# A change to a kernel

A Trainium2 kernel in raw Bass. Each change is traced through the code before it is run; then its result is given, and at the end why.

## The inputs

From the reference program:

~~~python
kernel_name = 'mk_decoder_preln_d1_seqx_r8_6cd3f8'
~~~

The reference program's inputs, by name, type and shape:

~~~text
x: float32 [8, 128, 256]
ctx_2048: float32 [8, 128, 256]
L0_attn_Wq: float32 [256, 256]
L0_attn_bq: float32 [256]
L0_attn_Wk: float32 [256, 64]
L0_attn_bk: float32 [64]
L0_attn_Wv: float32 [256, 64]
L0_attn_bv: float32 [64]
L0_attn_Wo: float32 [256, 256]
L0_attn_bo: float32 [256]
L0_ffn_gate_w: float32 [16, 256]
L0_ffn_sgate_w: float32 [1, 256]
L0_ffn_w13: float32 [16, 352, 256]
L0_ffn_w2: float32 [16, 256, 176]
L0_ffn_shared_gate_up_w: float32 [1408, 256]
L0_ffn_shared_down_w: float32 [256, 704]
~~~

## The kernel

This version passes the check below. Parts that the changes do not touch are left out, as marked.

~~~python
from contextlib import ExitStack
import numpy as np
import concourse.bass as bass
from concourse import mybir
F32 = mybir.dt.float32
F32R = mybir.dt.float32r
BF16 = mybir.dt.bfloat16
U32 = mybir.dt.uint32
U16 = mybir.dt.uint16
ALU = mybir.AluOpType
ACT = mybir.ActivationFunctionType
AX = mybir.AxisListType
B, T, D = 8, 128, 256
NH, DH, NG = 16, 16, 4
# ... lines 15 to 20 stand in the diff
TOPK = 4
NE, HE, HS = 16, 176, 704
HID = NE * HE + HS
NC = -(-HID // 128)
RING = 4
PARTS = 3
NCO = NE + 1
HALF = 512
NHALF = B * T // HALF
HB = B // NHALF
WROW = KC * 256 + D
SCALE = DH ** -0.5
EPS = 1e-5
MASKED = -1e30
WARM = (11, 2, 10, 3)
def decoder_layer(nc, x_in, ctx_in, wqkv_in, bqkv_in, wo_in, bo_in, rope_in, masks_in, gate_in,
                  chunks_in, select_in, ident_in, iota_in, out):
    ctx = ExitStack()
    with ctx:
        def sb(name, shape, dt=F32):
            return ctx.enter_context(nc.sbuf_tensor(name, shape, dt))
        def bank(name, dt=F32):
            return ctx.enter_context(nc.psum_tensor(name, [128, 2048 // mybir.dt.size(dt)], dt))
        def sem(name):
            return ctx.enter_context(nc.semaphore(name))
        ident = sb("ident", [128, 128])
# ... lines 47 to 51 left out
        wo = sb("wo", [128, KC, D])
        bo = sb("bo", [128, D])
        gate = sb("gate", [128, KC, NCO + 1])
        gate_h = sb("gate_h", [128, KC, NCO + 1], F32R)
        gate_l = sb("gate_l", [128, KC, NCO + 1], F32R)
# ... lines 57 to 70 stand in the diff
        xt1 = sb("xt1", [128, KC, 128])
# ... lines 72 to 86 stand in the diff
        values_t = sb("values_t", [128, BLK, 128])
        inv = sb("inv", [128, NH])
        attn = sb("attn", [128, D])
        attn_t = sb("attn_t", [128, KC, 128])
        values_tc = sb("values_tc", [128, BLK, 128])
# ... lines 92 to 94 left out
        mv2 = sb("mv2", [128, 2, 2])
        ve2 = sb("ve2", [128, 2])
        rstd2 = sb("rstd2", [128, 2])
# ... lines 98 to 120 left out
        gu = sb("gu", [128, 2, HALF])
        hid = sb("hid", [128, 2, HALF])
# ... lines 123 to 129 stand in the diff
        ps_g, ps_u, ps_c, ps_y, ps_t = [pb[0], pb[1]], [pb[2], pb[3]], pb[4], [pb[5], pb[6]], pb[7]
        x_first = sem("x_first")
# ... lines 132 to 140 left out
        pads_ready = sem("pads_ready")
# ... lines 142 to 146 left out
        rstd1_ready = sem("rstd1_ready")
# ... lines 148 to 152 left out
        qkv_psum = sem("qkv_psum")
        qkv_ready = sem("qkv_ready")
# ... lines 155 to 161 stand in the diff
        max_ready = [sem("max_ready_s"), sem("max_ready_c")]
        probs_ready = [sem("probs_ready_s"), sem("probs_ready_c")]
        probs_t_psum = [sem("probs_t_psum_s"), sem("probs_t_psum_c")]
        probs_t_ready = [[sem("probs_t_ready_s0"), sem("probs_t_ready_s1")],
                         [sem("probs_t_ready_c0"), sem("probs_t_ready_c1")]]
        values_psum = [sem("values_psum_s"), sem("values_psum_c")]
        values_taken = [sem("values_taken_s"), sem("values_taken_c")]
# ... lines 169 to 172 left out
        attn_t_ready = sem("attn_t_ready")
        wo_psum = sem("wo_psum")
        x2_ready = sem("x2_ready")
        stat_ready = [sem("stat_ready_s"), sem("stat_ready_c")]
        mv_ready = [sem("mv_ready_s"), sem("mv_ready_c")]
# ... lines 178 to 184 stand in the diff
        qtc_ready = sem("qtc_ready")
        x3_ready = sem("x3_ready")
# ... lines 187 to 213 left out
        y_stored = sem("y_stored")
        block = ctx.enter_context(nc.Block())
        SELF, CROSS = 0, 1
        def store(sp, half, pair):
# ... lines 218 to 224 stand in the diff
            sp.dma_start(wqkv[:, :, :], wqkv_in.rearrange("(k p) n -> p k n", p=128)).then_inc(wqkv_loaded, 16)
            sp.dma_start(rope[:, :, :], rope_in).then_inc(rope_loaded, 16)
            sp.dma_start(x[:, 2:B, :], x_in[2:B].rearrange("b p d -> p b d")).then_inc(x_rest, 16)
            sp.dma_start(ctx_sb[:, :, :], ctx_in.rearrange("b p d -> p b d")).then_inc(ctx_loaded, 16)
            sp.dma_start(gate[:, :, :], gate_in.rearrange("(k p) n -> p k n", p=128)).then_inc(gate_loaded, 16)
            sp.dma_start(iota[:, :], iota_in.partition_broadcast(128)).then_inc(gate_loaded, 16)
            def load_chunk(n, c, r):
                if not isinstance(n, int) or n >= RING:
                    sp.wait_ge(wl_ready, n - RING + 1)
                    sp.wait_ge(co_psum, n - RING + 1)
                sp.dma_start(w_raw[:, r, :], chunks_in[bass.ds(c, 1)].rearrange("c p n -> p (c n)")).then_inc(w_loaded[r], 16)
                sp.dma_start(sel[:, r, :].bitcast(U16), select_in[bass.ds(c, 1)].rearrange("c p n -> p (c n)")).then_inc(w_loaded[r], 16)
# ... lines 237 to 242 left out
            for half in range(NHALF):
                for pair in range(2):
                    store(sp, half, pair)
            sp.wait_ge(y_stored, 16 * NHALF * 2)
# ... lines 247 to 262 stand in the diff
            pool.tensor_copy(ident_b[:, :], ident[:, :]).then_inc(ident_b_ready, 1)
            pool.wait_ge(var1_ready, 2)
            pool.tensor_tensor(rstd1[:, 2:B], ve1[:, 2:B], expo[:, 2:B], ALU.pow).then_inc(rstd1_ready, 1)
# ... lines 266 to 268 left out
            for b in range(B):
                ins = pool.tensor_tensor(x2[:, b, :], x[:, b, :], bo[:, :], ALU.add)
            ins.then_inc(xb_ready, 1)
            pool.wait_ge(ctx_loaded, 16)
            def inverse_deviation(kind, b):
                pool.wait_ge(ve_ready[kind], b + 1)
                pool.tensor_tensor(rstd2[:, kind:kind + 1], ve2[:, kind:kind + 1], expo[:, 0:1], ALU.pow
                                   ).then_inc(rstd_ready[kind], 1)
            def pad_context(c):
                if not isinstance(c, int) or c:
                    pool.wait_ge(values_psum[CROSS], 2 * c)
# ... lines 280 to 290 stand in the diff
            with pool.Fori(2, B) as t:
                iteration(t, True, True)
# ... lines 293 to 307 left out
        def _(act):
            act.dma_start(ident[:, :], ident_in).then_inc(ident_loaded, 16)
            act.dma_start(bqkv[:, :], bqkv_in.partition_broadcast(128)).then_inc(rope_loaded, 16)
            act.dma_start(masks[:, :, :].bitcast(U16), masks_in).then_inc(masks_loaded, 16)
            act.dma_start(bo[:, :], bo_in.partition_broadcast(128)).then_inc(wo_loaded, 16)
            act.dma_start(wo[:, :, :], wo_in.rearrange("(k p) n -> p k n", p=128)).then_inc(wo_loaded, 16)
            def front_a(f):
# ... lines 315 to 328 stand in the diff
                    for j in range(BLK):
                        ins = act.activation(probs[:, g, j, :], ps_s[g][:, 128 * j:128 * j + 128], ACT.Exp,
                                             bias=neg_max[:, g, j:j + 1])
                    ins.then_inc(probs_ready[kind], 1)
            def take_probs_t(kind, b, g):
# ... lines 334 to 343 stand in the diff
                               ).then_inc(attn_t_ready, 1)
            def take_xth(b, source):
                act.wait_ge(xt3_psum, b + 1)
                act.activation(xth[:, :, bass.ds(b * T, T)],
                               source[:, 0:KC * 128].rearrange("p (k n) -> p k n", k=KC), ACT.Copy
# ... lines 349 to 353 left out
            def route_exps(half):
# ... lines 355 to 357 left out
                act.activation(ex_g[:, bs], logits[:, bs, NE], ACT.Exp, scale=-1.0).then_inc(exps_ready, 1)
            def take_coefs(half):
                act.wait_ge(coef_psum, half + 1)
                act.activation(coef_t[:, half * HALF:(half + 1) * HALF], ps_w[0:PARTS * NCO, :].bitcast(BF16)[:, 0:HALF],
# ... lines 362 to 385 stand in the diff
                iteration(t, True, True)
            def high_part(n, r, m):
                act.wait_ge(w_loaded[r], 32 * (m + 1))
                if not isinstance(n, int) or n >= RING:
# ... lines 390 to 398 stand in the diff
            route_exps(0)
# ... lines 400 to 406 stand in the diff
                    r = (k + 2) % RING
                    high_part(n + 2, r, q + (k + 2) // RING)
                act.wait_ge(up_psum, 2 * n + 1)
                if not isinstance(n, int) or n >= 2:
# ... lines 411 to 415 left out
                act.activation(hid_h[:, k % 2, :], hid[:, k % 2, :], ACT.Copy).then_inc(hidh_ready, 1)
# ... lines 417 to 442 left out
        def _(dve):
            def one(ap, i):
                return ap[:, bass.ds(i, 1), :].rearrange("p b d -> p (b d)")
# ... lines 446 to 450 left out
            def first_norms(bs):
# ... lines 452 to 458 left out
                dve.tensor_scalar(ve1[:, bs], mv1[:, bs, 1], EPS, None, ALU.add).then_inc(var1_ready, 1)
            def front_n(f):
                dve.wait_ge(xt1_psum, f)
                dve.tensor_scalar(xn1[:, :], one(x, f), mv1[:, bass.ds(f, 1), 0], rstd1[:, bass.ds(f, 1)], ALU.subtract, ALU.mult).then_inc(xn1_ready, 1)
            def front_r(f):
                dve.wait_ge(qkv_psum, f + 1)
                dve.tensor_tensor(qkv[:, :], ps_w[:, 0:QKV], bqkv[:, :], ALU.add).then_inc(qkv_ready, 1)
                dve.wait_ge(qkv_ready, f + 1)
                halves = qkv[:, 0:ROT].rearrange("p (h s i) -> p h s i", s=2, i=DH // 2)
                sines = rope[:, 1, :].rearrange("p (h s i) -> p h s i", s=2, i=DH // 2)
                turn = swapped[:, :].rearrange("p (h s i) -> p h s i", s=2, i=DH // 2)
                dve.tensor_tensor(turned[:, :], qkv[:, 0:ROT], rope[:, 0, :], ALU.mult).then_inc(rope_step, 1)
# ... lines 471 to 493 stand in the diff
                    dve.tensor_reduce(neg_max[:, g, :], ps_s[g].rearrange("p (j n) -> p j n", j=BLK), AX.X, ALU.max,
                                      negate=True).then_inc(max_ready[kind], 1)
            def take_probs_t(kind, b, g):
# ... lines 497 to 506 stand in the diff
                dve.reciprocal(inverse[:, :], heads[:, :, DH]).then_inc(inv_ready[kind], 1)
                dve.wait_ge(inv_ready[kind], b + 1)
                if kind == SELF:
                    heads = heads.rearrange("p (j g) c -> p j g c", j=BLK)
                    dve.tensor_tensor(result[:, :].rearrange("p (g j d) -> p j g d", g=NG, j=BLK), heads[:, :, :, 0:DH],
                                      inverse[:, :].rearrange("p (j g) -> p j g", j=BLK).unsqueeze(3).broadcast_to([128, BLK, NG, DH]),
                                      ALU.mult).then_inc(attn_ready[kind], 1)
# ... lines 514 to 519 left out
            def statistics(kind, b):
                rows, rows_ready = ((x2, x2_ready), (x3, x3_ready))[kind]
                dve.wait_ge(rows_ready, b + 1)
                carry_wait(2 * kind)
                dve.bn_stats(stat2[:, kind, :], one(rows, b)).then_inc(stat_ready[kind], 1)
                dve.wait_ge(stat_ready[kind], b + 1)
                carry_wait(2 * kind + 1)
                dve.bn_aggr(mv2[:, kind, :], stat2[:, kind, :]).then_inc(mv_ready[kind], 1)
# ... lines 528 to 530 left out
            def cross_rows(b):
                normalise(CROSS, b, inv_c, attn_c)
                dve.wait_ge(attn_ready[CROSS], b + 1)
                dve.tensor_tensor(one(x3, b), attn_c[:, :], one(x2, b), ALU.add).then_inc(x3_ready, 1)
            def third_norm(b):
# ... lines 536 to 574 stand in the diff
                if cross_on:
                    take_probs_t(CROSS, t - 1, 0)
                front_k(t + 1)
                if cross_on:
                    take_probs_t(CROSS, t - 1, 1)
                front_v(t + 1)
                if cross_on:
                    take_probs_t(CROSS, t - 1, 3)
                dve.wait_ge(wo_psum, t + 1)
                if isinstance(t, int):
# ... lines 585 to 597 stand in the diff
            dve.wait_ge(rope_loaded, 32)
            front_r(0)
# ... lines 600 to 607 stand in the diff
            dve.tensor_tensor(gate_l[:, :, :], gate[:, :, :], gate_h[:, :, :].bitcast(F32), ALU.subtract
# ... lines 609 to 651 left out
            def route_sum(half):
# ... lines 653 to 655 left out
                link(dve.tensor_tensor(coef[:, bs, 0:NE], picked[:, 0, bs, :], over(ex_inv[:, bs], NE), ALU.mult))
            def route_parts(half):
                bs = slice(half * HB, (half + 1) * HB)
                link(dve.tensor_copy(coef_b[:, bs, 0, :], coef[:, bs, :]))
                link(dve.tensor_tensor(coef_r[:, 0, bs, :], coef[:, bs, :], coef_b[:, bs, 0, :], ALU.subtract))
# ... lines 661 to 668 stand in the diff
            row_max(CROSS, B - 1, 0)
            take_xtl(B - 2, ps_x)
            row_max(CROSS, B - 1, 1)
# ... lines 672 to 680 left out
            def chunk(n, k):
                dve.wait_ge(silu_ready, n + 1)
                dve.wait_ge(up_psum, 2 * n + 2)
                dve.tensor_tensor(gu[:, k % 2, :], silu[:, k % 2, :], ps_u[k % 2][:, :], ALU.mult).then_inc(gu_ready, 1)
# ... lines 685 to 688 left out
                dve.tensor_tensor(hid[:, k % 2, :], gu[:, k % 2, :], ps_c[:, :], ALU.mult).then_inc(hid_ready, 1)
# ... lines 690 to 694 left out
                dve.tensor_copy(y_t[:, 1, :], ps_y[1][:, :]).then_inc(yt_ready, 1)
# ... lines 696 to 702 stand in the diff
                if k == 0:
                    take_xtl(B - 1, ps_w)
# ... lines 705 to 724 left out
        def _(pe):
            def front_a(f):
# ... lines 727 to 729 left out
                for k in range(KC):
                    ins = pe.transpose(ps_w[:, 128 * k:128 * k + 128], xn1[:, 128 * k:128 * k + 128], ident[:, :])
                ins.then_inc(xt1_psum, 1)
            def front_b(f):
                pe.wait_ge(xt1_ready, f + 1)
# ... lines 735 to 758 stand in the diff
            def transpose_probs(kind, b, u):
                for g in (2 * u, 2 * u + 1):
                    pe.wait_ge(probs_ready[kind], 4 * b + g + 1)
                    for j in range(BLK):
                        ins = pe.transpose(ps_s[g][:, 128 * j:128 * j + 128], probs[:, g, j, :], ident[:, :])
# ... lines 764 to 771 stand in the diff
                        ins = pe.matmul(ps_o[out_rows, :], v_pad[:, g, :],
                                        probs_t[:, g, :, :].rearrange("p j n -> p (j n)"), start=True, stop=True)
                        continue
                    for j in range(BLK):
                        ins = pe.matmul(ps_o[out_rows, 128 * j:128 * j + 128], c_pad[:, j, g, :], probs_t[:, g, j, :],
                                        start=True, stop=True)
                ins.then_inc(values_psum[kind], 1)
            def turn_values(kind, b):
                pe.wait_ge(values_taken[kind], b + 1)
                for j in range(BLK):
                    ins = pe.transpose(ps_o[:, 128 * j:128 * j + 128], (values_t if kind == SELF else values_tc)[:, j, :],
                                       ident[:, :])
                ins.then_inc(rows_psum[kind], 1)
            def turn_attn(b):
                pe.wait_ge(attn_ready[SELF], b + 1)
                for k in range(KC):
                    ins = pe.transpose(ps_x[:, 128 * k:128 * k + 128], attn[:, 128 * k:128 * k + 128], ident[:, :])
                ins.then_inc(attn_t_psum, 1)
            def project(b):
                pe.wait_ge(attn_t_ready, b + 1)
                pe.wait_ge(kt_ready, b + 2)
# ... lines 793 to 811 stand in the diff
                for k in range(KC):
                    ins = pe.transpose(target[:, 128 * k:128 * k + 128], xn3[:, 128 * k:128 * k + 128], ident[:, :])
# ... lines 814 to 841 stand in the diff
                    scores(CROSS, c, 1)
# ... lines 843 to 857 stand in the diff
            def three(outs, pairs_h, pairs_l, first, last):
# ... lines 859 to 862 left out
                for i, (w, m) in enumerate(todo):
                    ins = pe.matmul(outs, w, m, start=first and i == 0, stop=last and i == len(todo) - 1,
# ... lines 865 to 873 left out
            def turn_logits(half):
                pe.wait_ge(lt_ready, half + 1)
                for i in range(HB):
                    b = half * HB + i
                    ins = pe.transpose(ps_w[:, (NCO + 1) * i:(NCO + 1) * (i + 1)], logits_t[:, T * b:T * b + T],
                                       ident[0:NCO + 1, 0:NCO + 1])
                ins.then_inc(logits_psum, 1)
            def turn_coefs(half):
                pe.wait_ge(coef_ready, half + 1)
                for i in range(HB):
                    ins = pe.transpose(ps_w[0:PARTS * NCO, :].bitcast(BF16)[:, T * i:T * i + T],
                                       coef_b[:, half * HB + i, :, :].rearrange("p s e -> p (s e)"), ident_b[:, :])
                ins.then_inc(coef_psum, 1)
            def keep_clock(n):
                for _ in range(n):
                    pe.matmul(ps_s[0], zero_b[:, 0:128], zero_b[:, :], start=True, stop=True)
# ... lines 890 to 902 stand in the diff
            pe.wait_ge(wo_loaded, 32)
# ... lines 904 to 906 left out
                iteration(t, True, True)
# ... lines 908 to 919 stand in the diff
            transpose_probs(CROSS, B - 1, 1)
# ... lines 921 to 1009 left out
            for pair in range(2):
                turn_rows(NHALF - 1, pair)
def bf16_bits(table):
    return (table.astype(np.float32).view(np.uint32) >> 16).astype(np.uint16)
def lay_out(inputs):
# ... lines 1015 to 1022 stand in the diff
    freq = (1.0 / f(10000.0) ** (np.arange(half, dtype=f) * f(2.0) / f(DH))).astype(f)
    angle = (np.arange(T, dtype=f)[:, None] * freq[None, :]).astype(f)
    cos, sin = np.cos(angle).astype(f), np.sin(angle).astype(f)
    heads = ROT // DH
    got["rope_in"] = np.stack([np.tile(np.concatenate([cos, cos], 1), (1, heads)),
                               np.tile(np.concatenate([-sin, sin], 1), (1, heads))], axis=1).astype(f)
    i, j = np.arange(T)[:, None], np.arange(T)[None, :]
    seen = [(i >= j) & ((j >= i - 64) | (j < 4)), i >= j]
    got["masks_in"] = np.stack([np.tile(np.where(s, 0.0, MASKED), (1, BLK)) for s in seen], axis=1)
# ... lines 1032 to 1042 left out
    one = (owner.reshape(NC, 1, 128) == np.arange(NCO)[None, :, None])
# ... lines 1044 to 1058 left out
~~~

## The check

Each version is built for the chip and then run in the instruction-level simulator with its race detector on. The run must end, and the outputs must be finite and agree with the reference within bounds. A version can fail by a data race, a semaphore race, a deadlock, NaN or inf, wrong values, a read of memory that it has not written, or a refusal by the build. The simulator fills memory that was never written with NaN and refuses most reads of bytes that still belong to an earlier tile. The race detector takes semaphore waits and drains, with what follows from them, as order. Queue order serves between TensorE's matmuls and transposes, except in the row-tile case below; on another engine it does not order a compute instruction's write after an earlier compute instruction's read, whatever the distance. It also counts as data races, when nothing orders them, two engines on one PSUM bank and 32-partition quadrant, reads included; two matmuls from different row tiles of one tiling mode into one bank and quadrant; and two Pool instructions in which different Q7 cores both read or both write the same 16 partitions, the cores being counted from each operand's start partition. A wait on an engine's compute instruction covers its earlier compute instructions. Most reads of SBUF or PSUM bytes last written under another tensor's name are refused, padding included.

## Change 1, to the kernel above

~~~diff
--- before.py
+++ after.py
@@ -15,6 +15,7 @@
 PAD = 32
 BLK = 4
 ROWT = 4
+STK = 64
 KC = D // 128
 QKV = NH * DH + 2 * NG * DH
 ROT = NH * DH + NG * DH
@@ -57,14 +58,14 @@
         iota = sb("iota", [128, NE])
         expo = sb("expo", [128, B])
         zero_b = sb("zero_b", [128, HALF], BF16)
-        x = sb("x", [128, B + 1, D])
+        x = sb("x", [128, B + 2, D])
         ctx_sb = sb("ctx_sb", [128, B, D])
         x2 = sb("x2", [128, B, D])
         x3 = sb("x3", [128, B, D])
         stat1 = sb("stat1", [128, B, 6])
-        mv1 = sb("mv1", [128, B + 1, 2])
+        mv1 = sb("mv1", [128, B + 2, 2])
         ve1 = sb("ve1", [128, B])
-        rstd1 = sb("rstd1", [128, B + 1])
+        rstd1 = sb("rstd1", [128, B + 2])
         xth = sb("xth", [128, KC, B * T], F32R)
         xtl = sb("xtl", [128, KC, B * T], F32R)
         xn1 = sb("xn1", [128, D])
@@ -72,15 +73,19 @@
         qkv = sb("qkv", [128, QKV])
         turned = sb("turned", [128, ROT])
         swapped = sb("swapped", [128, ROT])
-        q_pad = sb("q_pad", [128, BLK, ROWT, PAD])
-        k_pad = sb("k_pad", [128, NG, PAD])
+        qk = sb("qk", [128, ROT])
+        q_stk = sb("q_stk", [128, NH, STK], F32R)
+        k_stk = sb("k_stk", [128, NG, STK], F32R)
         v_pad = sb("v_pad", [128, NG, PAD])
-        qt = sb("qt", [128, BLK, 128])
-        kt = sb("kt", [128, 128])
-        qc_pad = sb("qc_pad", [128, BLK, ROWT, PAD])
+        qt = sb("qt", [128, 2, BLK, 128], F32R)
+        kt = sb("kt", [128, 2, 128], F32R)
+        xn2 = sb("xn2", [128, D])
+        qc_stk = sb("qc_stk", [128, NH, STK], F32R)
+        ctx_rows = sb("ctx_rows", [128, D])
+        c_stk = sb("c_stk", [128, NH, STK], F32R)
         c_pad = sb("c_pad", [128, BLK, ROWT, PAD])
-        qtc = sb("qtc", [128, BLK, 128])
-        ktc = sb("ktc", [128, BLK, 128])
+        qtc = sb("qtc", [128, 2, BLK, 128], F32R)
+        ktc = sb("ktc", [128, 2, BLK, 128], F32R)
         neg_max = sb("neg_max", [128, ROWT, BLK])
         probs = sb("probs", [128, ROWT, BLK, 128])
         probs_t = sb("probs_t", [128, ROWT, BLK, 128])
@@ -123,7 +128,6 @@
         hid_h = sb("hid_h", [128, 2, HALF], F32R)
         hid_l = sb("hid_l", [128, 2, HALF], F32R)
         y_t = sb("y_t", [128, KC, HALF])
-        y = sb("y", [128, NHALF * 2, 2, D])
         pb = [bank(f"bank{i}") for i in range(8)]
         ps_s = [pb[g][:, :] for g in range(ROWT)]
         ps_x, ps_q, ps_o, ps_w = pb[4], pb[5], pb[6], pb[7]
@@ -155,7 +159,10 @@
         rope_step = sem("rope_step")
         v_ready = sem("v_ready")
         qk_ready = sem("qk_ready")
-        qkt_psum = sem("qkt_psum")
+        qk_high = sem("qk_high")
+        qk_low = sem("qk_low")
+        q_psum = sem("q_psum")
+        k_psum = sem("k_psum")
         qt_ready = sem("qt_ready")
         kt_ready = sem("kt_ready")
         scores_psum = [sem("scores_psum_s"), sem("scores_psum_c")]
@@ -178,7 +185,12 @@
         ve_ready = [sem("ve_ready_s"), sem("ve_ready_c")]
         rstd_ready = [sem("rstd_ready_s"), sem("rstd_ready_c")]
         xn2_ready = sem("xn2_ready")
+        xn2_high = sem("xn2_high")
+        xn2_low = sem("xn2_low")
         c_pad_ready = sem("c_pad_ready")
+        ctx_rows_ready = sem("ctx_rows_ready")
+        ctx_high = sem("ctx_high")
+        ctx_low = sem("ctx_low")
         ct_psum = sem("ct_psum")
         ktc_ready = sem("ktc_ready")
         qc_psum = sem("qc_psum")
@@ -218,7 +230,7 @@
             m = 2 * half + pair
             sp.wait_ge(y_ready, m + 1)
             b = m * 2
-            sp.dma_start(out[b:b + 2].rearrange("b p d -> p b d"), y[:, m, :, :]).then_inc(y_stored, 16)
+            sp.dma_start(out[b:b + 2].rearrange("b p d -> p b d"), x3[:, b:b + 2, :]).then_inc(y_stored, 16)
         @block.sync
         def _(sp):
             sp.dma_start(x[:, 0:2, :], x_in[0:2].rearrange("b p d -> p b d")).then_inc(x_first, 16)
@@ -247,16 +259,17 @@
         @block.gpsimd
         def _(pool):
             pool.memset(zero_b[:, :], 0.0).then_inc(zeros_ready, 1)
-            pool.memset(q_pad[:, :, :, :], 0.0).then_inc(pads_ready, 1)
-            pool.memset(k_pad[:, :, :], 0.0).then_inc(pads_ready, 1)
+            pool.memset(q_stk[:, :, :].bitcast(F32), 0.0).then_inc(pads_ready, 1)
+            pool.memset(k_stk[:, :, :].bitcast(F32), 0.0).then_inc(pads_ready, 1)
             pool.memset(v_pad[:, :, :], 1.0).then_inc(pads_ready, 1)
             pool.memset(expo[:, :], -0.5).then_inc(pads_ready, 1)
-            pool.memset(rstd1[:, B:B + 1], 0.0).then_inc(pads_ready, 1)
-            pool.memset(mv1[:, B:B + 1, :], 0.0).then_inc(pads_ready, 1)
-            pool.memset(qc_pad[:, :, :, :], 0.0).then_inc(pads_ready, 1)
+            pool.memset(rstd1[:, B:B + 2], 0.0).then_inc(pads_ready, 1)
+            pool.memset(mv1[:, B:B + 2, :], 0.0).then_inc(pads_ready, 1)
+            pool.memset(qc_stk[:, :, :].bitcast(F32), 0.0).then_inc(pads_ready, 1)
+            pool.memset(c_stk[:, :, :].bitcast(F32), 0.0).then_inc(pads_ready, 1)
             pool.memset(c_pad[:, :, :, :], 1.0).then_inc(pads_ready, 1)
-            pool.memset(x[:, B, :], 0.0).then_inc(pads_ready, 1)
-            pool.wait_ge(pads_ready, 9)
+            pool.memset(x[:, B:B + 2, :], 0.0).then_inc(pads_ready, 1)
+            pool.wait_ge(pads_ready, 10)
             pool.wait_ge(var1_ready, 1)
             pool.tensor_tensor(rstd1[:, 0:2], ve1[:, 0:2], expo[:, 0:2], ALU.pow).then_inc(rstd1_ready, 1)
             pool.wait_ge(ident_loaded, 16)
@@ -280,11 +293,26 @@
                 pool.tensor_copy(c_pad[:, :, :, 0:DH],
                                  ctx_sb[:, bass.ds(c, 1), :].rearrange("p b (j g d) -> p (b j) g d", j=BLK, g=ROWT)
                                  ).then_inc(c_pad_ready, 1)
+            def stack_context(c):
+                first = isinstance(c, int) and c == 0
+                source = ctx_sb[:, bass.ds(c, 1), :]
+                parts = c_stk[:, :, :].rearrange("p h (s d) -> p h s d", d=DH)
+                if not first:
+                    pool.wait_ge(ct_psum, 2 * c)
+                    pool.wait_ge(ctx_low, c)
+                pool.tensor_copy(parts[:, :, 0:3:2, :], source.rearrange("p b (h d) -> p (b h) d", h=NH)
+                                 .unsqueeze(2).broadcast_to([128, NH, 2, DH])).then_inc(ctx_high, 1)
+                pool.tensor_copy(ctx_rows[:, :], source.rearrange("p b d -> p (b d)")).then_inc(ctx_rows_ready, 1)
+                pool.wait_ge(ctx_high, c + 1)
+                pool.wait_ge(ctx_rows_ready, c + 1)
+                pool.tensor_tensor(parts[:, :, 1, :], ctx_rows[:, :].rearrange("p (h d) -> p h d", h=NH),
+                                   parts[:, :, 0, :].bitcast(F32), ALU.subtract).then_inc(ctx_low, 1)
             def iteration(t, cross_on, tail_on):
                 if cross_on:
                     pad_context(t - 1)
                 if tail_on:
                     inverse_deviation(CROSS, t - 2)
+                stack_context(t)
                 inverse_deviation(SELF, t)
             iteration(0, False, False)
             iteration(1, True, False)
@@ -315,14 +343,18 @@
                 act.wait_ge(xt1_psum, f + 1)
                 act.activation(xt1[:, :, :], ps_w[:, 0:KC * 128].rearrange("p (k n) -> p k n", k=KC), ACT.Copy
                                ).then_inc(xt1_ready, 1)
-            def front_c(f):
-                act.wait_ge(qkt_psum, f + 1)
-                act.activation(qt[:, :, :], ps_q[:, :].rearrange("p (j n) -> p j n", j=BLK), ACT.Copy, scale=SCALE
+            def front_c(f, u):
+                act.wait_ge(q_psum, 2 * f + u + 1)
+                act.activation(qt[:, u, :, :], ps_q[:, :].rearrange("p (j n) -> p j n", j=BLK), ACT.Copy, scale=SCALE
                                ).then_inc(qt_ready, 1)
-            def cross_q(c):
-                act.wait_ge(qc_psum, c + 1)
-                act.activation(qtc[:, :, :], ps_q[:, :].rearrange("p (j n) -> p j n", j=BLK), ACT.Copy, scale=SCALE
+            def cross_q(c, u):
+                act.wait_ge(qc_psum, 2 * c + u + 1)
+                act.activation(qtc[:, u, :, :], ps_q[:, :].rearrange("p (j n) -> p j n", j=BLK), ACT.Copy, scale=SCALE
                                ).then_inc(qtc_ready, 1)
+            def cross_k(c, u):
+                act.wait_ge(ct_psum, 2 * c + u + 1)
+                act.activation(ktc[:, u, :, :], ps_x[:, :].rearrange("p (j n) -> p j n", j=BLK), ACT.Copy
+                               ).then_inc(ktc_ready, 1)
             def exps(kind, b, u):
                 for g in (2 * u, 2 * u + 1):
                     act.wait_ge(max_ready[kind], 4 * b + g + 1)
@@ -334,10 +366,10 @@
                 act.wait_ge(probs_t_psum[kind], 4 * b + g + 1)
                 act.activation(probs_t[:, g, :, :], ps_s[g].rearrange("p (j n) -> p j n", j=BLK), ACT.Copy
                                ).then_inc(probs_t_ready[kind][g // 2], 1)
-            def take_values(b):
-                act.wait_ge(values_psum[CROSS], 2 * b + 2)
-                act.activation(values_tc[:, :, :], ps_o[:, :].rearrange("p (j n) -> p j n", j=BLK), ACT.Copy
-                               ).then_inc(values_taken[CROSS], 1)
+            def take_values(kind, b):
+                act.wait_ge(values_psum[kind], 2 * b + 2)
+                act.activation((values_t if kind == SELF else values_tc)[:, :, :],
+                               ps_o[:, :].rearrange("p (j n) -> p j n", j=BLK), ACT.Copy).then_inc(values_taken[kind], 1)
             def take_attn_t(b):
                 act.wait_ge(attn_t_psum, b + 1)
                 act.activation(attn_t[:, :, :], ps_x[:, 0:KC * 128].rearrange("p (k n) -> p k n", k=KC), ACT.Copy
@@ -362,24 +394,31 @@
                                ACT.Copy).then_inc(coef_t_ready, 1)
             def iteration(t, cross_on, tail_on):
                 if tail_on:
-                    take_values(t - 2)
+                    take_values(CROSS, t - 2)
                 exps(SELF, t, 0)
                 front_a(t + 1)
+                if cross_on:
+                    cross_k(t - 1, 0)
+                    cross_q(t - 1, 0)
                 exps(SELF, t, 1)
                 if cross_on:
-                    cross_q(t - 1)
+                    cross_k(t - 1, 1)
+                    cross_q(t - 1, 1)
                 take_probs_t(SELF, t, 2)
+                take_values(SELF, t)
                 if tail_on:
                     take_xth(t - 2, ps_x)
                 if cross_on:
                     exps(CROSS, t - 1, 0)
                     exps(CROSS, t - 1, 1)
                 take_attn_t(t)
+                front_c(t + 1, 0)
                 if cross_on:
                     take_probs_t(CROSS, t - 1, 2)
-                front_c(t + 1)
+                front_c(t + 1, 1)
             front_a(0)
-            front_c(0)
+            front_c(0, 0)
+            front_c(0, 1)
             iteration(0, False, False)
             iteration(1, True, False)
             with act.Fori(2, B) as t:
@@ -390,9 +429,11 @@
                     act.wait_ge(down_done, n - RING + 1)
                 act.activation(w_h[:, r, :], w_raw[:, r, :], ACT.Copy).then_inc(wh_ready, 1)
             high_part(0, 0, 0)
-            take_values(B - 2)
+            take_values(CROSS, B - 2)
             take_logits_t(0)
-            cross_q(B - 1)
+            for u in range(2):
+                cross_k(B - 1, u)
+                cross_q(B - 1, u)
             high_part(1, 1, 0)
             take_xth(B - 2, ps_x)
             exps(CROSS, B - 1, 0)
@@ -400,7 +441,7 @@
             exps(CROSS, B - 1, 1)
             take_probs_t(CROSS, B - 1, 1)
             take_probs_t(CROSS, B - 1, 2)
-            take_values(B - 1)
+            take_values(CROSS, B - 1)
             take_coefs(0)
             def chunk(n, k, q, ahead=True):
                 if ahead:
@@ -471,23 +512,31 @@
                 dve.tensor_tensor(turn[:, :, 0, :], halves[:, :, 1, :], sines[:, :, 0, :], ALU.mult).then_inc(rope_step, 1)
                 dve.tensor_tensor(turn[:, :, 1, :], halves[:, :, 0, :], sines[:, :, 1, :], ALU.mult).then_inc(rope_step, 1)
             def front_p(f):
+                nq = NH * DH
                 dve.wait_ge(rope_step, 3 * (f + 1))
-                nq = NH * DH
-                dve.tensor_tensor(q_pad[:, :, :, 0:DH].rearrange("p j g d -> p g j d"),
-                                  turned[:, 0:nq].rearrange("p (g j d) -> p g j d", g=NG, j=BLK),
-                                  swapped[:, 0:nq].rearrange("p (g j d) -> p g j d", g=NG, j=BLK), ALU.add
-                                  ).then_inc(qk_ready, 1)
-                dve.tensor_tensor(k_pad[:, :, 0:DH],
-                                  turned[:, nq:ROT].rearrange("p (g d) -> p g d", g=NG),
-                                  swapped[:, nq:ROT].rearrange("p (g d) -> p g d", g=NG), ALU.add).then_inc(qk_ready, 1)
+                dve.tensor_tensor(qk[:, :], turned[:, :], swapped[:, :], ALU.add).then_inc(qk_ready, 1)
+                queries = qk[:, 0:nq].rearrange("p (h d) -> p h d", h=NH)
+                keys = qk[:, nq:ROT].rearrange("p (h d) -> p h d", h=NG)
+                q_parts = q_stk[:, :, :].rearrange("p h (s d) -> p h s d", d=DH)
+                k_parts = k_stk[:, :, :].rearrange("p h (s d) -> p h s d", d=DH)
+                dve.wait_ge(qk_ready, f + 1)
+                dve.tensor_copy(q_parts[:, :, 0:2, :], queries.unsqueeze(2).broadcast_to([128, NH, 2, DH])
+                                ).then_inc(qk_high, 1)
+                dve.tensor_copy(k_parts[:, :, 0:3:2, :], keys.unsqueeze(2).broadcast_to([128, NG, 2, DH])
+                                ).then_inc(qk_high, 1)
+                dve.wait_ge(qk_high, 2 * f + 2)
+                dve.tensor_tensor(q_parts[:, :, 2, :], queries, q_parts[:, :, 0, :].bitcast(F32), ALU.subtract
+                                  ).then_inc(qk_low, 1)
+                dve.tensor_tensor(k_parts[:, :, 1, :], keys, k_parts[:, :, 0, :].bitcast(F32), ALU.subtract
+                                  ).then_inc(qk_low, 1)
             def front_v(f):
                 if not isinstance(f, int) or f:
                     dve.wait_ge(values_psum[SELF], 2 * f)
                 dve.tensor_copy(v_pad[:, :, 0:DH], qkv[:, ROT:QKV].rearrange("p (g d) -> p g d", g=NG)
                                 ).then_inc(v_ready, 1)
             def front_k(f):
-                dve.wait_ge(qkt_psum, f + 1)
-                dve.tensor_copy(kt[:, :], ps_w[:, 0:128]).then_inc(kt_ready, 1)
+                dve.wait_ge(k_psum, f + 1)
+                dve.tensor_copy(kt[:, :, :], ps_w[:, 0:256].rearrange("p (u n) -> p u n", u=2)).then_inc(kt_ready, 1)
             def row_max(kind, b, u):
                 for g in (2 * u, 2 * u + 1):
                     dve.wait_ge(scores_psum[kind], 4 * b + g + 1)
@@ -497,10 +546,6 @@
                 dve.wait_ge(probs_t_psum[kind], 4 * b + g + 1)
                 dve.tensor_copy(probs_t[:, g, :, :], ps_s[g].rearrange("p (j n) -> p j n", j=BLK)
                                 ).then_inc(probs_t_ready[kind][g // 2], 1)
-            def take_values(b):
-                dve.wait_ge(values_psum[SELF], 2 * b + 2)
-                dve.tensor_copy(values_t[:, :, :], ps_o[:, :].rearrange("p (j n) -> p j n", j=BLK)
-                                ).then_inc(values_taken[SELF], 1)
             def normalise(kind, b, inverse, result):
                 dve.wait_ge(rows_psum[kind], b + 1)
                 heads = ps_o[:, :].rearrange("p (h c) -> p h c", h=NH)
@@ -536,39 +581,49 @@
                 dve.wait_ge(rstd_ready[CROSS], b + 1)
                 dve.tensor_scalar(xn3[:, :], one(x3, b), mv2[:, CROSS, 0:1], rstd2[:, CROSS:CROSS + 1],
                                   ALU.subtract, ALU.mult).then_inc(xn3_ready, 1)
+            def second_norm(b):
+                dve.wait_ge(rstd_ready[SELF], b + 1)
+                dve.tensor_scalar(xn2[:, :], one(x2, b), mv2[:, SELF, 0:1], rstd2[:, SELF:SELF + 1],
+                                  ALU.subtract, ALU.mult).then_inc(xn2_ready, 1)
+            def stack_queries(b):
+                queries = xn2[:, :].rearrange("p (h d) -> p h d", h=NH)
+                parts = qc_stk[:, :, :].rearrange("p h (s d) -> p h s d", d=DH)
+                dve.wait_ge(xn2_ready, b + 1)
+                dve.tensor_copy(parts[:, :, 0:2, :], queries.unsqueeze(2).broadcast_to([128, NH, 2, DH])
+                                ).then_inc(xn2_high, 1)
+                dve.wait_ge(xn2_high, b + 1)
+                dve.tensor_tensor(parts[:, :, 2, :], queries, parts[:, :, 0, :].bitcast(F32), ALU.subtract
+                                  ).then_inc(xn2_low, 1)
             def take_xtl(b, source):
                 dve.wait_ge(xth_ready, b + 1)
                 cols = bass.ds(b * T, T)
                 dve.tensor_tensor(xtl[:, :, cols], source[:, 0:KC * 128].rearrange("p (k n) -> p k n", k=KC),
                                   xth[:, :, cols].bitcast(F32), ALU.subtract).then_inc(xtl_ready, 1)
-            def take_keys(c):
-                dve.wait_ge(ct_psum, c + 1)
-                dve.tensor_copy(ktc[:, :, :], ps_x[:, :].rearrange("p (j n) -> p j n", j=BLK)).then_inc(ktc_ready, 1)
             def iteration(t, cross_on, tail_on):
-                front_n(t + 1)
+                if cross_on:
+                    second_norm(t - 1)
                 row_max(SELF, t, 0)
+                if cross_on:
+                    stack_queries(t - 1)
+                row_max(SELF, t, 1)
                 if tail_on:
                     cross_rows(t - 2)
-                row_max(SELF, t, 1)
-                if not cross_on and not tail_on:
+                if not cross_on:
                     dve.wait_ge(x_rest, 16)
                     first_norms(slice(2, B))
-                if cross_on:
-                    take_keys(t - 1)
                 if tail_on:
                     statistics(CROSS, t - 2)
                 take_probs_t(SELF, t, 0)
                 take_probs_t(SELF, t, 1)
                 if tail_on:
                     third_norm(t - 2)
+                front_r(t + 1)
                 take_probs_t(SELF, t, 3)
-                front_r(t + 1)
                 if cross_on:
                     row_max(CROSS, t - 1, 0)
-                take_values(t)
+                front_p(t + 1)
                 if tail_on:
                     take_xtl(t - 2, ps_x)
-                front_p(t + 1)
                 if cross_on:
                     row_max(CROSS, t - 1, 1)
                 normalise(SELF, t, inv, attn)
@@ -585,13 +640,11 @@
                     dve.wait_ge(xb_ready, 1)
                 dve.tensor_tensor(one(x2, t), ps_w[:, 0:D], one(x2, t), ALU.add).then_inc(x2_ready, 1)
                 statistics(SELF, t)
-                dve.wait_ge(rstd_ready[SELF], t + 1)
-                dve.tensor_scalar(qc_pad[:, :, :, 0:DH],
-                                  one(x2, t).rearrange("p (j g d) -> p j g d", j=BLK, g=ROWT),
-                                  mv2[:, SELF, 0:1], rstd2[:, SELF:SELF + 1], ALU.subtract, ALU.mult
-                                  ).then_inc(xn2_ready, 1)
+                if isinstance(t, int):
+                    dve.wait_ge(rstd1_ready, 2)
+                front_n(t + 2)
             dve.wait_ge(x_first, 16)
-            dve.wait_ge(pads_ready, 9)
+            dve.wait_ge(pads_ready, 10)
             first_norms(slice(0, 2))
             dve.wait_ge(rstd1_ready, 1)
             front_n(0)
@@ -600,8 +653,8 @@
             front_p(0)
             front_v(0)
             front_k(0)
+            front_n(1)
             iteration(0, False, False)
-            dve.wait_ge(rstd1_ready, 2)
             dve.wait_ge(gate_loaded, 32)
             dve.tensor_copy(gate_h[:, :, :], gate[:, :, :]).then_inc(gate_h_ready, 1)
             dve.wait_ge(gate_h_ready, 1)
@@ -661,8 +714,9 @@
                 link(dve.tensor_copy(coef_b[:, bs, 1, :], coef_r[:, 0, bs, :]))
                 link(dve.tensor_tensor(coef_r[:, 1, bs, :], coef_r[:, 0, bs, :], coef_b[:, bs, 1, :], ALU.subtract))
                 dve.tensor_copy(coef_b[:, bs, 2, :], coef_r[:, 1, bs, :]).then_inc(coef_ready, 1)
+            second_norm(B - 1)
+            stack_queries(B - 1)
             cross_rows(B - 2)
-            take_keys(B - 1)
             statistics(CROSS, B - 2)
             third_norm(B - 2)
             route_shift(0)
@@ -696,7 +750,7 @@
             def sum_rows(half, pair):
                 m = 2 * half + pair
                 dve.wait_ge(y_psum, m + 1)
-                dve.tensor_tensor(y[:, m, :, :], ps_t[:, :].rearrange("p (b d) -> p b d", b=2),
+                dve.tensor_tensor(x3[:, 2 * m:2 * m + 2, :], ps_t[:, :].rearrange("p (b d) -> p b d", b=2),
                                   x3[:, 2 * m:2 * m + 2, :], ALU.add).then_inc(y_ready, 1)
             for k in range(RING):
                 chunk(k, k)
@@ -735,24 +789,31 @@
                 for k in range(KC):
                     ins = pe.matmul(ps_w[:, 0:QKV], xt1[:, k, :], wqkv[:, k, :], start=k == 0, stop=k == KC - 1)
                 ins.then_inc(qkv_psum, 1)
-            def front_c(f):
-                pe.wait_ge(qk_ready, 2 * f + 2)
-                if not isinstance(f, int) or f >= 2:
-                    pe.wait_ge(qtc_ready, f - 1)
+            def stacked(parts, first):
+                return parts[:, first:first + 2, :].rearrange("p h s -> p (h s)").bitcast(F32)
+            def front_c(f, u):
+                pe.wait_ge(qk_low, 2 * f + 2)
+                if u:
+                    pe.wait_ge(qt_ready, 2 * f + 1)
+                elif not isinstance(f, int) or f >= 2:
+                    pe.wait_ge(qtc_ready, 2 * (f - 1))
                 for j in range(BLK):
-                    pe.transpose(ps_q[:, 128 * j:128 * j + 128], q_pad[:, j, :, :].rearrange("p g d -> p (g d)"),
-                                 ident[:, :])
-                pe.transpose(ps_w[:, 0:128], k_pad[:, :, :].rearrange("p g d -> p (g d)"), ident[:, :]
-                             ).then_inc(qkt_psum, 1)
+                    first = 2 * BLK * u + 2 * j
+                    ins = pe.transpose(ps_q[:, 128 * j:128 * j + 128], stacked(q_stk, first), ident[:, :])
+                ins.then_inc(q_psum, 1)
+                if u == 0:
+                    for v in range(2):
+                        ins = pe.transpose(ps_w[:, 128 * v:128 * v + 128], stacked(k_stk, 2 * v), ident[:, :])
+                    ins.then_inc(k_psum, 1)
             def scores(kind, b, u):
                 queries = qt if kind == SELF else qtc
                 for g in (2 * u, 2 * u + 1):
                     pe.matmul(ps_s[g], ident_b[:, :], masks[:, kind, :], start=True, stop=False)
                 for j in range(BLK):
                     for g in (2 * u, 2 * u + 1):
-                        rows = slice(PAD * g, PAD * g + DH)
-                        keys = kt[rows, :] if kind == SELF else ktc[rows, j, :]
-                        ins = pe.matmul(ps_s[g][:, 128 * j:128 * j + 128], queries[rows, j, :], keys,
+                        rows = slice(STK * (g % 2), STK * (g % 2) + STK)
+                        keys = kt[rows, u, :] if kind == SELF else ktc[rows, u, j, :]
+                        ins = pe.matmul(ps_s[g][:, 128 * j:128 * j + 128], queries[rows, u, j, :], keys,
                                         start=False, stop=j == BLK - 1)
                         if j == BLK - 1:
                             ins.then_inc(scores_psum[kind], 1)
@@ -764,8 +825,7 @@
                     ins.then_inc(probs_t_psum[kind], 1)
             def values(kind, b, u):
                 pe.wait_ge(probs_t_ready[kind][u], 2 * b + 2)
-                if kind == SELF:
-                    pe.wait_ge(v_ready, b + 1)
+                pe.wait_ge(v_ready if kind == SELF else c_pad_ready, b + 1)
                 for g in (2 * u, 2 * u + 1):
                     out_rows = slice(PAD * g, PAD * g + PAD)
                     if kind == SELF:
@@ -793,19 +853,26 @@
                 for k in range(KC):
                     ins = pe.matmul(ps_w[:, 0:D], attn_t[:, k, :], wo[:, k, :], start=k == 0, stop=k == KC - 1)
                 ins.then_inc(wo_psum, 1)
-            def cross_keys(c):
-                pe.wait_ge(c_pad_ready, c + 1)
-                pe.wait_ge(attn_t_ready, c + 1)
+            def cross_keys(c, u):
+                pe.wait_ge(ctx_high, c + 1)
+                pe.wait_ge(ctx_low, c + 1)
+                if u:
+                    pe.wait_ge(ktc_ready, 2 * c + 1)
+                else:
+                    pe.wait_ge(attn_t_ready, c + 1)
                 for j in range(BLK):
-                    ins = pe.transpose(ps_x[:, 128 * j:128 * j + 128],
-                                       c_pad[:, j, :, :].rearrange("p g d -> p (g d)"), ident[:, :])
+                    first = BLK * j + 2 * u
+                    ins = pe.transpose(ps_x[:, 128 * j:128 * j + 128], stacked(c_stk, first), ident[:, :])
                 ins.then_inc(ct_psum, 1)
-            def cross_queries(c):
-                pe.wait_ge(xn2_ready, c + 1)
-                pe.wait_ge(qt_ready, c + 2)
+            def cross_queries(c, u):
+                pe.wait_ge(xn2_low, c + 1)
+                if u:
+                    pe.wait_ge(qtc_ready, 2 * c + 1)
+                else:
+                    pe.wait_ge(qt_ready, 2 * (c + 2))
                 for j in range(BLK):
-                    ins = pe.transpose(ps_q[:, 128 * j:128 * j + 128],
-                                       qc_pad[:, j, :, :].rearrange("p g d -> p (g d)"), ident[:, :])
+                    first = BLK * j + 2 * u
+                    ins = pe.transpose(ps_q[:, 128 * j:128 * j + 128], stacked(qc_stk, first), ident[:, :])
                 ins.then_inc(qc_psum, 1)
             def third_norm(b, target):
                 pe.wait_ge(xn3_ready, b + 1)
@@ -814,28 +881,35 @@
                 ins.then_inc(xt3_psum, 1)
             def iteration(t, cross_on, tail_on):
                 c = t - 1
-                pe.wait_ge(qt_ready, t + 1)
+                pe.wait_ge(qt_ready, 2 * t + 1)
                 pe.wait_ge(kt_ready, t + 1)
                 scores(SELF, t, 0)
                 if tail_on:
                     turn_values(CROSS, t - 2)
+                pe.wait_ge(qt_ready, 2 * t + 2)
                 scores(SELF, t, 1)
                 front_a(t + 1)
                 if cross_on:
-                    cross_keys(c)
-                    cross_queries(c)
+                    cross_keys(c, 0)
+                    cross_queries(c, 0)
                 transpose_probs(SELF, t, 0)
                 front_b(t + 1)
+                if cross_on:
+                    cross_keys(c, 1)
+                    cross_queries(c, 1)
                 transpose_probs(SELF, t, 1)
                 if cross_on:
-                    pe.wait_ge(qtc_ready, t)
-                    pe.wait_ge(ktc_ready, t)
+                    pe.wait_ge(qtc_ready, 2 * t - 1)
+                    pe.wait_ge(ktc_ready, 2 * t - 1)
                     pe.wait_ge(probs_t_ready[SELF][0], 2 * t + 2)
                     scores(CROSS, c, 0)
                 if tail_on:
                     pe.wait_ge(attn_ready[CROSS], t - 1)
                 values(SELF, t, 0)
                 values(SELF, t, 1)
+                if cross_on:
+                    pe.wait_ge(qtc_ready, 2 * t)
+                    pe.wait_ge(ktc_ready, 2 * t)
                 if tail_on:
                     third_norm(t - 2, ps_x)
                 if cross_on:
@@ -843,15 +917,14 @@
                 turn_values(SELF, t)
                 if cross_on:
                     transpose_probs(CROSS, c, 0)
-                front_c(t + 1)
+                front_c(t + 1, 0)
                 if tail_on:
                     pe.wait_ge(xtl_ready, t - 1)
-                elif cross_on:
-                    pe.wait_ge(ktc_ready, t)
                 turn_attn(t)
                 if cross_on:
                     transpose_probs(CROSS, c, 1)
                 project(t)
+                front_c(t + 1, 1)
                 if cross_on:
                     values(CROSS, c, 0)
                     values(CROSS, c, 1)
@@ -890,13 +963,14 @@
             pe.wait_ge(zeros_ready, 1)
             keep_clock(WARM[0])
             pe.wait_ge(ident_loaded, 16)
-            pe.wait_ge(pads_ready, 9)
+            pe.wait_ge(pads_ready, 10)
             front_a(0)
             keep_clock(WARM[1])
             pe.wait_ge(wqkv_loaded, 16)
             front_b(0)
             keep_clock(WARM[2])
-            front_c(0)
+            front_c(0, 0)
+            front_c(0, 1)
             keep_clock(WARM[3])
             pe.wait_ge(ident_b_ready, 1)
             pe.wait_ge(masks_loaded, 16)
@@ -908,12 +982,14 @@
             pe.wait_ge(x2_ready, B)
             route_logits(0)
             turn_values(CROSS, B - 2)
-            cross_keys(B - 1)
-            cross_queries(B - 1)
+            cross_keys(B - 1, 0)
+            cross_queries(B - 1, 0)
             turn_logits(0)
-            pe.wait_ge(qtc_ready, B)
-            pe.wait_ge(ktc_ready, B)
+            cross_keys(B - 1, 1)
+            cross_queries(B - 1, 1)
             scores(CROSS, B - 1, 0)
+            pe.wait_ge(qtc_ready, 2 * B)
+            pe.wait_ge(ktc_ready, 2 * B)
             third_norm(B - 2, ps_x)
             scores(CROSS, B - 1, 1)
             transpose_probs(CROSS, B - 1, 0)
@@ -1015,8 +1091,10 @@
     a = {k: np.asarray(v) for k, v in inputs.items()}
     f = np.float32
     got = {"x_in": a["x"], "ctx_in": a["ctx_2048"]}
-    got["wqkv_in"] = np.concatenate([a["L0_attn_Wq"], a["L0_attn_Wk"], a["L0_attn_Wv"]], axis=1)
-    got["bqkv_in"] = np.concatenate([a["L0_attn_bq"], a["L0_attn_bk"], a["L0_attn_bv"]])
+    heads = np.arange(NH).reshape(2, 2, BLK).transpose(0, 2, 1).reshape(-1)
+    columns = (heads[:, None] * DH + np.arange(DH)).reshape(-1)
+    got["wqkv_in"] = np.concatenate([a["L0_attn_Wq"][:, columns], a["L0_attn_Wk"], a["L0_attn_Wv"]], axis=1)
+    got["bqkv_in"] = np.concatenate([a["L0_attn_bq"][columns], a["L0_attn_bk"], a["L0_attn_bv"]])
     got["wo_in"] = a["L0_attn_Wo"]
     got["bo_in"] = a["L0_attn_bo"]
     half = DH // 2
~~~

### Trace

1. Hunks, in order.
- `STK`; `x`, `mv1`, `rstd1` grow to B+2.
- Stacked F32R `q_stk`, `k_stk`, `qc_stk`, `c_stk` replace the padded q and k tiles; `qk`, `xn2`, `ctx_rows` are new; `qt`, `kt`, `qtc`, `ktc` gain a half index u.
- `y` goes; `x3` is summed in place and stored.
- Semaphores: `qkt_psum` out; `qk_high`, `qk_low`, `q_psum`, `k_psum`, `xn2_high`, `xn2_low`, `ctx_rows_ready`, `ctx_high`, `ctx_low` in.
- Pool: memsets and `stack_context`.
- ACT: `front_c`, `cross_q`, `cross_k` by halves; takes `take_values(SELF)`.
- DVE: `front_p` splits high and low; `second_norm`, `stack_queries`; `front_n(t + 2)` at the iteration's end.
- PE: halves of transposes, 64-row score tiles, moved waits, a new tail.
- Host: query columns permuted.

2. Does the arithmetic match? Query slots hold high, high, low, 0; key slots 0 and 2 (`0:3:2`) are high, slot 1 low, slot 3 zero. The 64-row product is qh·kh + qh·kl + ql·kh. SCALE is 0.25, an exact factor. Self position 8u+2j+i needs head 4(2u+i)+j. `reshape(2, 2, BLK).transpose(0, 2, 1)` puts head 8u+4i+j there, and the biases are permuted likewise. Cross uses `first = BLK * j + 2 * u`, head 4j+g, as `c_pad` has it. RoPE tables repeat per head. The values agree if the F32R writes round.

3. Initialisation. Memsets incrementing `pads_ready`: q_stk, k_stk, v_pad, expo, rstd1, mv1, qc_stk, c_stk, c_pad, x: ten, and all three waits ask for 10. `front_n` reaches f = 9 at t = 7, index B+1, inside B+2 rows and zeroed.

4. `front_n` timing. `front_n(t+2)` waits `xt1_psum` ≥ t+2, which `front_a(t+1)` gives early in PE iteration t. At t = 0, f = 2 needs `rstd1_ready` 2; `first_norms(slice(2, B))` is earlier in that DVE iteration, and Pool reaches its second power without needing anything later. At t = 7 the count is 9 after `front_a(8)`. No cycle.

5. Pool `stack_context(c)`. Could it overwrite c_stk under PE? It waits `ct_psum` ≥ 2c, the second half of c−1. At c = 2 that is 4, given by `cross_keys(1, 1)` in PE iteration 2. The subtract waits `ctx_high` and `ctx_rows_ready`; the next ctx_rows write waits `ctx_low`. Does Pool block itself? PE iteration t needs `ctx_low` ≥ t, made in Pool iteration t−1, before the SELF deviation that DVE's `second_norm(t−1)` needs. All eight contexts are stacked. Operands start at partition 0, so each Q7 core stays on its own partitions. The removed `c_pad_ready` wait reappears in `values`.

6. DVE reuse of its own buffers. In `front_p(f)` the copies follow `qk_ready`, the subtracts follow `qk_high` 2f+2, and PE waits `qk_low` 2f+2. Could q_stk be overwritten while `front_c(t, 1)` reads it? `front_p(t+1)` comes after `row_max(SELF, t, ...)`, whose `scores_psum` comes from a later PE instruction. The qkv overwrite in `front_r(t+1)` follows the read in `front_v(t)`; `statistics` waited on `x2_ready` between them. xn2 is written after `rstd_ready`; its prior readers precede waits on later DVE increments. qc_stk is rewritten after `row_max(SELF, t, 0)`, beyond the last `cross_queries`. mv2's SELF read is covered by the `xn2_ready` wait. `carry_wait` is left out and unchanged.

7. Bank 5 (ps_q). `front_c(f, 0)` waits `qtc_ready` ≥ 2(f−1): at f = 2 that is 2, both halves of c = 0. At f = 1 none is needed, since iteration 0 waited `qt_ready` 2. Half 1 waits `qt_ready` 2f+1. `cross_queries(c, 0)` waits 2(c+2), which is 2t+2, given by `front_c(t, 1)`; half 1 waits `qtc_ready` 2c+1. Every read is finished before the next write.

8. Bank 4 (ps_x). `cross_keys(c, 0)` waits `attn_t_ready` t; half 1 waits `ktc_ready` 2c+1; `third_norm` comes after `ktc_ready` 2t. `turn_attn` waits `xtl_ready` in the tail case; with only cross_on, the `ktc_ready` 2t wait has already passed. Closed.

9. Bank 7 (ps_w). `front_b` follows ACT's xt1 read; k transposes follow `qk_low`, hence front_r's read; `project` waits `kt_ready` t+2; `front_a` needs `xn1_ready`, now after the x2 add. Bank 6: `values_taken`, `attn_ready[CROSS]` and `turn_attn`'s wait on `attn_ready[SELF]` separate its uses. values_t moved to ACT under the same count 2b+2.

10. Is there a circular wait at a middle trip, t = 3? ACT: exps S0, front_a, cross halves 0, exps S1, cross halves 1. PE: scores, front_a(4), cross halves 0 after DVE's `stack_queries(2)`, transpose S0, front_b(4), cross halves 1, transpose S1. DVE does `row_max` 0, `stack_queries`, `row_max` 1, so exps S1 is fed. `front_r(4)` before `take_probs_t(SELF, 3, 3)` waits only for front_b(4), already issued ahead of transpose S1. Later, `front_c(4, 0)` needs `front_p(4)`, ahead of `normalise` on DVE; ACT takes attn_t before `front_c(4, 0)`, while PE issues both before `project`. `front_c(4, 1)` then finds `qt_ready` 9. The order progresses.

11. Tail: does `scores(CROSS, B - 1, 0)` before the 2B waits read unfinished qtc? The second-half calls already wait `ktc_ready` and `qtc_ready` 15, which are the first halves. `cross_queries(7, 0)` needs `qt_ready` 18, which `front_c(8, 1)` gives. ACT's loop alternates cross_k and cross_q in PE's order. The 2B waits precede `third_norm` and half 1. route_logits' bank is left out; the `x2_ready` B wait fits ps_w.

12. Row tiles: within one half, g%2 = 0 writes one bank from rows 0–63 and g%2 = 1 another from rows 64–127. The 128-row mask matmul is another tiling mode. So no two row tiles of one mode share a bank. Both score operands are F32R and written as F32R by ACT or DVE; the transposes read F32 views throughout.

13. In-place x3: `sum_rows` writes x3 rows 2m and 2m+1, then `y_ready` m+1 releases the DMA of the same rows. Nothing rewrites them. SBUF grows 19,724 bytes and loses 8,192; the total cannot be formed. Net eight more semaphores.

14. One uncertainty is Pool's rounding into F32R: without it the context's low part would be lost. The Trainium skill does not say that Pool rounds there. No printed line shows a fault. The riskiest access is the rewriting of c_stk by Pool under PE's transposes, closed by `pool.wait_ge(ct_psum, 2 * c)`. The forecast is a pass.

Verdict before the run: it passes the check (chance of passing: 77 in 100).

### Result

The version passed the check.

## Why change 1 passed

A near version failed with a data race:

~~~text
RaceCondition: Single-core race (core 0)
READ(c_pad) without proper synchronization with prior op WRITE(c_pad) which is Pool instruction #32, but this READ is only synchronized with Pool instructions through #31.
Prior Instruction I-271 :  PL TensorCopy out=[dt.float32@c_pad_set:[[512, 128], [32, 16], [1, 16]]] in=[dt.float32@ctx_sb_set:[[2048, 128], [1, 256]]]  update:S[c_pad_ready]++1
Current Instruction I-1967 :  PE Matmult wait:S[probs_t_ready_c0]>=2 out=[dt.float32@bank6_set:[[512, 32], [1, 128]]] in=[dt.float32@probs_t_set:[[2048, 128], [1, 128]], dt.float32@c_pad_set:[[512, 128], [1, 32]]] start_tensor_calc=True stop_tensor_calc=True tile_size=(128, 32) tile_position=(0, 0) 
~~~

From that version to this one:

~~~diff
--- before.py
+++ after.py
@@ -826,6 +826,5 @@
             def values(kind, b, u):
                 pe.wait_ge(probs_t_ready[kind][u], 2 * b + 2)
-                if kind == SELF:
-                    pe.wait_ge(v_ready, b + 1)
+                pe.wait_ge(v_ready if kind == SELF else c_pad_ready, b + 1)
                 for g in (2 * u, 2 * u + 1):
                     out_rows = slice(PAD * g, PAD * g + PAD)
~~~

The easiest break was `c_pad`. Before the change PE learned of Pool's `c_pad` copy through `cross_keys`, which held `pe.wait_ge(c_pad_ready, c + 1)` because it transposed `c_pad`. The change makes `cross_keys` read `c_stk` and wait on `ctx_high` and `ctx_low`, so that wait goes, while `values(CROSS, ...)` still uses `c_pad[:, j, g, :]` as a matmul operand.

The line that keeps it right is `pe.wait_ge(v_ready if kind == SELF else c_pad_ready, b + 1)`.

Beyond `probs_t_ready`, the near version waits in `values` only for `v_ready`, and only for SELF. Its message names the pair: Pool's TensorCopy I-271 writes `c_pad` and increments `c_pad_ready`; PE's Matmult I-1967 reads `c_pad` after waiting only on `probs_t_ready_c0`. PE is ordered with Pool through instruction #31, and the copy is #32. That fits the code: in Pool's `iteration(1, ...)`, `pad_context(0)` comes after `iteration(0, ...)`, whose `stack_context(0)` and `inverse_deviation(SELF, 0)` are what the cross path for c = 0 waits for.

The rule is the check's: a cross-engine read needs a semaphore wait that covers the write. The Trainium skill's overview likewise says that engines run in parallel and synchronise only through semaphores.

On a chip. No chip run of this version is shown, and a pass in the simulator leaves that open.

The trace in hindsight. The forecast was right. Step 5 holds the deciding remark, in one sentence: "The removed `c_pad_ready` wait reappears in `values`." It did not test whether another wait already covered the copy, and step 14 named `c_stk` as the riskiest access instead.

Step 6 is false for t = 0 at "`statistics` waited on `x2_ready` between them": `front_v(0)` stands before iteration 0, and `front_r(1)` comes ahead of that iteration's `statistics`. There `row_max`'s wait on `scores_psum` gives the order, because PE issues those scores after its wait for `kt_ready` 1, which `front_k(0)` gives after `front_v(0)`. No number in the trace recounts wrong.

The pass settles step 14's doubt about Pool's write into F32R for the simulator only. Step 9 rested partly on `front_a`'s left-out lines, step 11 on the left-out `route_logits`, and step 13 formed no space total.

To carry over. When a change moves an engine's read to a new buffer and takes the old buffer's wait with it, list that engine's remaining reads of the old buffer and find, for each, a wait that covers its latest write.
